# A change to a kernel

A Trainium2 kernel in Tile. Each change is traced through the code before it is run; then its result is given, and at the end why.

## The inputs

From the reference program:

~~~python
kernel_name = 'mk_recurrent_d2_jaxref_r4_5bc175'
~~~

The reference program's inputs, by name, type and shape:

~~~text
L0_attn_x: float32 [4, 1024, 256]
L0_attn_Wz: float32 [256, 256]
L0_attn_bz: float32 [256]
L0_attn_Wh: float32 [256, 256]
L0_attn_bh: float32 [256]
L0_ffn_gate_weight: float32 [16, 256]
L0_ffn_e_bias: float32 [16]
L0_ffn_gate_proj: float32 [16, 128, 256]
L0_ffn_up_proj: float32 [16, 128, 256]
L0_ffn_down_proj: float32 [16, 256, 128]
L1_attn_theta: float32 [16, 16]
L1_attn_W_c: float32 [256, 256]
L1_attn_b_c: float32 [256]
L1_ffn_router_w: float32 [16, 256]
L1_ffn_correction_bias: float32 [16]
L1_ffn_gate_w: float32 [16, 256, 64]
L1_ffn_up_w: float32 [16, 256, 64]
L1_ffn_down_w: float32 [16, 64, 256]
L1_ffn_shared_gate_w: float32 [512, 256]
L1_ffn_shared_up_w: float32 [512, 256]
L1_ffn_shared_down_w: float32 [256, 512]
~~~

## The kernel

This version passes the check below. Parts that the changes do not touch are left out, as marked.

~~~python
from contextlib import ExitStack, contextmanager
import concourse.bass as bass
from concourse.bass_types import dram_disjoint_views
import concourse.tile as tile
from concourse import mybir
from concourse.masks import make_identity
from concourse._compat import with_exitstack
F32 = mybir.dt.float32
F16 = mybir.dt.float16
I32 = mybir.dt.int32
AF = mybir.ActivationFunctionType
ALU = mybir.AluOpType
AX = mybir.AxisListType
P = 128
B, S, D = 4, 1024, 256
NT = S // P
KC = D // P
TB = 512
NQ = S // TB
NS = TB // P
XB, GB, QB, OB = 8, 4, 3, 3
E, G = 16, 4
TOPK = 4
GROUPS = ((0, 1), (2, 3))
HALVES = (((0, 0), (0, 1), (1, 0)), ((1, 1), (2, 0), (2, 1), (3, 0), (3, 1)))
QUAD = 4
I1 = 64
INFO = 5
WE = 3 * D
WE1 = 2 * D
def slot_tiles(n):
    return -(-(n * TOPK // P + E - 1) // QUAD) * QUAD
EPS = 1e-5
BIG = 1e30
TWO_PI_NORMED = (6.28125, 0.0019353071795864769)
TWO_PI_ANY = (6.28125, 0.00193500518798828125, 3.0199159819567e-07)
INV_2PI = 0.15915494309189535
MARK = P / 2 + 0.5
SETTLED = 3.0
PIECE = 1.0
PAIR, ATTEND, SHARE, ROUTED = 0.81, 1.4, 2.6, 0.64
INDIRECT = 1.27
CLEAR = 18.0
LANDING = 8.0
MAGIC = 12582912.0
HALF_PI = 1.5707963267948966
# ... lines 47 to 65 left out
):
    nc = tc.nc
    const = ctx.enter_context(tc.tile_pool(name="const", bufs=1))
    wpool = ctx.enter_context(tc.tile_pool(name="wpool", bufs=1))
    xpool = ctx.enter_context(tc.tile_pool(name="xpool", bufs=1))
    work = ctx.enter_context(tc.tile_pool(name="work", bufs=2))
    small = ctx.enter_context(tc.tile_pool(name="small", bufs=2))
    psum = ctx.enter_context(tc.tile_pool(name="psum", bufs=2, space=bass.MemoryType.PSUM))
    side = ["mm"]
    def bank(tag, bufs):
        tag = side[0] if tag == "side" else tag
        return psum.tile([P, 512], F32, tag=tag, name=tag, bufs=bufs)
    def halves(dram, b):
        return dram[b].rearrange("(c p) d -> p c d", p=P)
    def load_half(dram, b, q, tag="x", bufs=XB):
        width = D + INFO if tag == "x" else D
        t = xpool.tile([P, NS, width], F32, tag=tag, name=f"{tag}_half", bufs=bufs)
        nc.sync.dma_start(out=t[:, :, 0:D], in_=halves(dram, b)[:, q * NS : (q + 1) * NS, :])
        return t[:, :, 0:D]
    x1 = nc.dram_tensor("x1", (B, S, D), F32).ap()
    hs = {part: load_half(x, *part) for part in HALVES[0]}
    r0w_sb = const.tile([P, KC, E], F32, tag="r0w", name="r0w_sb")
    nc.sync.dma_start(out=r0w_sb, in_=r0w)
    r0b_sb = const.tile([P, E], F32, tag="r0b", name="r0b_sb")
    nc.sync.dma_start(out=r0b_sb, in_=r0b.partition_broadcast(P))
    wzh_sb = const.tile([P, KC, 2 * D], F32, tag="wzh", name="wzh_sb")
    nc.sync.dma_start(out=wzh_sb, in_=wzh)
    bzh_sb = const.tile([P, 2 * KC], F32, tag="bzh", name="bzh_sb")
    nc.sync.dma_start(out=bzh_sb, in_=b_zh)
    th_sb = const.tile([P, KC], F32, tag="theta", name="th_sb")
    nc.sync.dma_start(out=th_sb, in_=theta)
    wc_sb = const.tile([P, KC, D], F32, tag="wc", name="wc_sb")
    nc.sync.dma_start(out=wc_sb, in_=wc)
    bc_sb = const.tile([P, D], F32, tag="bc", name="bc_sb")
    nc.sync.dma_start(out=bc_sb, in_=bc.partition_broadcast(P))
    r1w_sb = const.tile([P, KC, E], F32, tag="r1w", name="r1w_sb")
    nc.sync.dma_start(out=r1w_sb, in_=r1w)
    r1b_sb = const.tile([P, E], F32, tag="r1b", name="r1b_sb")
    nc.sync.dma_start(out=r1b_sb, in_=r1b.partition_broadcast(P))
    ident = const.tile([P, P], F32, tag="ident", name="ident")
    make_identity(nc, ident)
    runs = {}
    for n in (G, E):
        m = const.tile([P, max(2 * NT, *(len(h) * NS for h in HALVES)), n], F32, tag=f"run{n}", name=f"run{n}")
        nc.gpsimd.memset(m, 1.0)
        nc.gpsimd.memset(m[:, :, 0:1], 0.0)
        runs[n] = m
    ones = const.tile([P, P], F32, tag="ones", name="ones")
    nc.gpsimd.memset(ones, 1.0)
    before_ = const.tile([P, P], F32, tag="before", name="before_")
    nc.gpsimd.memset(before_, 1.0)
    nc.gpsimd.affine_select(
        out=before_, in_=before_, compare_op=ALU.is_gt, fill=0.0, base=0, pattern=[[1, P]], channel_multiplier=-1
    )
    NU = slot_tiles(B * S)
    count0 = const.tile([P, NU], F32, tag="count0", name="count0")
    nc.gpsimd.iota(count0, [[1, NU]], base=0, channel_multiplier=0, allow_small_or_imprecise_dtypes=True)
    slot_no = const.tile([P, NU], F32, tag="slot_no", name="slot_no")
    nc.gpsimd.iota(slot_no, [[P, NU]], base=0, channel_multiplier=1, allow_small_or_imprecise_dtypes=True)
    result0 = const.tile([P, B * NT], F32, tag="result0", name="result0")
    nc.gpsimd.iota(
        result0, [[P * TOPK, B * NT]], base=0, channel_multiplier=TOPK, allow_small_or_imprecise_dtypes=True
    )
    half_pi = const.tile([P, 1], F32, tag="half_pi", name="half_pi")
    nc.gpsimd.memset(half_pi, HALF_PI)
    hb_sb = const.tile([P, 2 * KC], F32, tag="hb", name="hb_sb")
    nc.vector.tensor_scalar(hb_sb, bzh_sb, 0.5, None, ALU.mult)
    b21_sb = const.tile([P, 2 * KC], F32, tag="b21", name="b21_sb")
    nc.vector.tensor_scalar(b21_sb, bzh_sb, 2.0, 1.0, ALU.mult, ALU.add)
    half = const.tile([P, 1], F32, tag="half", name="half")
    nc.gpsimd.memset(half, 0.5)
    def cos_reduced(dst, src, tmp, parts):
        nc.vector.tensor_scalar(tmp, src, INV_2PI, MAGIC, ALU.mult, ALU.add)
        yield
        nc.vector.tensor_scalar(tmp, tmp, MAGIC, None, ALU.subtract)
        yield
        at = src
        for part in parts:
            nc.vector.scalar_tensor_tensor(dst, tmp, -part, at, ALU.mult, ALU.add)
            at = dst
            yield
        nc.vector.scalar_tensor_tensor(dst, dst, -1.0, dst, ALU.mult, ALU.max)
    def latest(engine):
        return next(i for i in reversed(nc.cur_bb.bb.instructions) if i.engine == engine)
    def norm_transposed(parts, xnT, tag, by_vector=()):
        n = len(parts) * NS
        mv = small.tile([P, n, 2], F32, tag="mv", name="mv")
        for i, (q, src, dst) in enumerate(parts):
            stats = small.tile([P, NS, 6], F32, tag="stats", name="stats")
            for c in range(NS):
                nc.vector.bn_stats(stats[:, c, :], src[:, c, :])
                nc.vector.bn_aggr(mv[:, i * NS + c, :], stats[:, c, :])
                if c % 2:
                    yield PIECE
        va = small.tile([P, n], F32, tag="va", name="va")
        nc.vector.tensor_scalar(va, mv[:, :, 1], EPS, None, ALU.add)
        y = small.tile([P, n], F32, tag="rstd", name="rstd")
        bits = y.bitcast(I32)
        nc.vector.tensor_scalar(bits, va.bitcast(I32), 1, None, ALU.arith_shift_right)
        nc.vector.tensor_scalar(bits, bits, -1.0, float(0x5F3759DF), ALU.mult, ALU.add)
        t = small.tile([P, n], F32, tag="newton", name="newton", bufs=1)
        for _ in range(3):
            nc.vector.tensor_tensor(t, y, y, ALU.mult)
            nc.vector.scalar_tensor_tensor(t, t, -0.5, va, ALU.mult, ALU.mult)
            nc.vector.scalar_tensor_tensor(y, t, 1.5, y, ALU.add, ALU.mult)
        shift = small.tile([P, n], F32, tag="shift", name="shift")
        nc.vector.scalar_tensor_tensor(shift, mv[:, :, 0], -1.0, y, ALU.mult, ALU.mult)
        yield PIECE
        for i, (q, src, dst) in enumerate(parts):
            for s in range(NS):
                c = i * NS + s
                if q in by_vector:
                    nc.vector.tensor_scalar(
                        dst[:, s, 0:D], src[:, s, :], y[:, c : c + 1], shift[:, c : c + 1], ALU.mult, ALU.add
                    )
                else:
                    nc.scalar.activation(
                        dst[:, s, 0:D], src[:, s, :], AF.Identity, bias=shift[:, c : c + 1], scale=y[:, c : c + 1]
                    )
                if s % 2:
                    yield PIECE
            yield SETTLED
            for kc in range(KC):
                tp = bank(tag, 2)
                for s in range(NS):
                    nc.tensor.transpose(tp[:, s * P : (s + 1) * P], dst[:, s, kc * P : (kc + 1) * P], ident)
                if kc == 0:
                    nc.vector.tensor_copy(xnT[:, kc, q * TB : (q + 1) * TB], tp)
                else:
                    nc.scalar.copy(xnT[:, kc, q * TB : (q + 1) * TB], tp)
                yield PIECE
    def transposed_tile():
        return work.tile([P, KC, S], F32, tag="xnT", name="xnT", bufs=3)
    def chosen(v, least, quota, n):
        nt = v.shape[1]
        shape = [P, nt, n]
        flat = "p t n -> p (t n)"
        gt = small.tile(shape, F32, tag=f"gt{n}", name=f"gt{n}", bufs=1)
        nc.vector.tensor_tensor(gt, v, least.to_broadcast(shape), ALU.is_gt)
        eq = small.tile(shape, F32, tag=f"eq{n}", name=f"eq{n}", bufs=1)
# ... lines 206 to 208 left out
        above = small.tile([P, nt, 1], F32, tag="above", name="above", bufs=1)
        nc.vector.tensor_reduce(above, gt, AX.X, ALU.add)
        place = small.tile(shape, F32, tag=f"place{n}", name=f"place{n}", bufs=1)
# ... lines 212 to 222 left out
    def two_of_four(v, tag):
# ... lines 224 to 226 left out
        hi = small.tile([P, 2 * m], F32, tag=f"hi{tag}", name=f"hi{tag}", bufs=1)
        lo = small.tile([P, 2 * m], F32, tag=f"lo{tag}", name=f"lo{tag}", bufs=1)
# ... lines 229 to 232 left out
        first = small.tile([P, m], F32, tag=f"first{tag}", name=f"first{tag}", bufs=1)
        second = small.tile([P, m], F32, tag=f"second{tag}", name=f"second{tag}", bufs=1)
        rest = small.tile([P, m], F32, tag=f"rest{tag}", name=f"rest{tag}", bufs=1)
# ... lines 236 to 240 left out
    def logits(lg, at, xnT, rw, tiles=range(NT)):
        for at, c in zip(range(at, 512, E), tiles):
            for kc in range(KC):
                nc.tensor.matmul(
                    lg[:, at : at + E],
                    lhsT=xnT[:, kc, c * P : (c + 1) * P],
                    rhs=rw[:, kc, :],
                    start=(kc == 0),
                    stop=(kc == KC - 1),
                )
        spent(len(tiles) * 0.44)
    def route(lg, nt, rb, masked_low):
        shape = [P, nt, E]
        flat = "p t e -> p (t e)"
        sc = small.tile(shape, F32, tag="sc", name="sc", bufs=1)
        nc.scalar.activation(sc.rearrange(flat), lg[:, 0 : nt * E], AF.Tanh, scale=0.5)
        nc.vector.tensor_scalar(sc, sc, 0.5, 0.5, ALU.mult, ALU.add)
        sb = small.tile(shape, F32, tag="sb", name="sb", bufs=1)
# ... lines 259 to 262 left out
        gs = small.tile([P, nt, G], F32, tag="gs", name="gs", bufs=1)
# ... lines 264 to 275 left out
        if masked_low:
            pen = small.tile([P, nt, G], F32, tag="pen", name="pen", bufs=1)
# ... lines 278 to 282 left out
        top = small.tile([P, nt, 8], F32, tag="top", name="top", bufs=1)
# ... lines 284 to 290 left out
    def normalized(comb):
        nt = comb.shape[1]
        den = small.tile([P, nt, 1], F32, tag="cden", name="cden", bufs=1)
        nc.vector.tensor_reduce(den, comb, AX.X, ALU.add)
        nc.vector.tensor_scalar(den, den, 2.0, 2e-20, ALU.mult, ALU.add)
        nc.vector.reciprocal(den, den)
        nc.vector.tensor_tensor(comb, comb, den.to_broadcast([P, nt, E]), ALU.mult)
        return comb
    def places(em, g, step, tag):
        nt = em.shape[1]
        nu = slot_tiles(nt * P)
        shape = [P, nt, E]
# ... lines 303 to 309 left out
        tot = small.tile([P, E, nt], F32, tag=f"eq{E}", name="tot", bufs=1)
        nc.vector.tensor_copy(tot.rearrange("p e t -> p t e"), in_tile)
        upto = small.tile([P, E, nt], F32, tag=f"place{E}", name="upto", bufs=1)
# ... lines 313 to 320 left out
        ends = small.tile([P, E + 1], F32, tag="ends", name="ends", bufs=1)
# ... lines 322 to 324 left out
        tiles = small.tile([P, E], F32, tag="tiles", name="tiles", bufs=1)
# ... lines 326 to 329 left out
        last = small.tile([P, E], F32, tag="last", name="last", bufs=1)
        nc.vector.tensor_tensor_scan(last, ones[:, 0:E], tiles, 0.0, ALU.mult, ALU.add)
        base = small.tile([P, E, 1], F32, tag="base", name="base", bufs=1)
# ... lines 333 to 336 left out
        nc.vector.tensor_tensor(upto, upto, tot, ALU.subtract)
        nc.vector.tensor_tensor(upto, upto, base.to_broadcast([P, E, nt]), ALU.add)
        pos = small.tile(shape, F32, tag=f"eq{E}", name="pos", bufs=1)
        nc.vector.tensor_tensor(
# ... lines 341 to 345 left out
        top = small.tile([P, nt, 8], F32, tag=f"slot{g % 2}", name="slot", bufs=1)
        for c in range(nt):
            nc.vector.max(top[:, c, :], pos[:, c, :])
            if c % NT == NT - 1:
                yield PIECE
        mark = top[:, :, 0:TOPK]
        yield PIECE
        rest = small.tile([P, nt, TOPK], F32, tag="ptile", name="ptile", bufs=1)
        nc.vector.tensor_scalar(rest, mark, 1.0 / P, MAGIC, ALU.mult, ALU.add)
        nc.vector.tensor_scalar(rest, rest, MAGIC, 1.0 - QUAD * P, ALU.subtract, ALU.mult)
        nc.vector.scalar_tensor_tensor(rest, mark, float(QUAD), rest, ALU.mult, ALU.add)
        quad = small.tile([P, nt, TOPK], F32, tag="pin", name="pin", bufs=1)
        nc.vector.tensor_scalar(quad, mark, 1.0 / (QUAD * P), 0.5 / QUAD - 0.75, ALU.mult, ALU.add)
        nc.vector.tensor_scalar(quad, quad, MAGIC, None, ALU.add)
        nc.vector.tensor_scalar(quad, quad, MAGIC, float(QUAD * P - QUAD), ALU.subtract, ALU.mult)
        row = small.tile([P, nt, TOPK], I32, tag=f"row{g}", name="row", bufs=1)
        nc.vector.scalar_tensor_tensor(row, quad, QUAD * P - 1.0 - QUAD * MARK, rest, ALU.add, ALU.add)
        expert = small.tile([1, nu, 1], F32, tag="expert", name="expert", bufs=1)
        for t in range(0, nu, 16):
            n = min(16, nu - t)
            done = small.tile([1, n, E], F32, tag="wide", name="done", bufs=1)
            nc.vector.tensor_tensor(
                done,
                last[0:1, :].unsqueeze(1).to_broadcast([1, n, E]),
                count0[0:1, t : t + n].unsqueeze(2).to_broadcast([1, n, E]),
                ALU.is_le,
            )
            nc.vector.tensor_reduce(expert[:, t : t + n, :], done, AX.X, ALU.add)
        of_tile = small.tile([1, nu], I32, tag=f"of_tile{g}", name="of_tile", bufs=1)
        nc.vector.tensor_scalar(of_tile, expert[:, :, 0], float(E - 1), float(step), ALU.min, ALU.mult)
        return row, top, of_tile
    def weights_by_slot(comb, top, pos, g):
        nt = comb.shape[1]
        w = small.tile([P, nt, TOPK], F32, tag=f"wk{g}", name="wk", bufs=1)
        for i in range(0, nt, NS):
            ts = slice(i, i + NS)
            shape = [P, NS, TOPK, E]
            yield PIECE
            hit = small.tile(shape, F32, tag="wide", name="hit", bufs=1)
            nc.vector.tensor_tensor(
                hit,
                pos[:, ts, :].unsqueeze(2).to_broadcast(shape),
                top[:, ts, 0:TOPK].unsqueeze(3).to_broadcast(shape),
                ALU.is_equal,
            )
            yield PIECE
            nc.vector.tensor_tensor(hit, hit, comb[:, ts, :].unsqueeze(2).to_broadcast(shape), ALU.mult)
            nc.vector.tensor_reduce(w[:, ts, :].unsqueeze(3), hit, AX.X, ALU.add)
        return w
    def twice_silu(dst, t, v):
        nc.scalar.activation(t, v, AF.Tanh, scale=0.5)
        nc.vector.scalar_tensor_tensor(dst, t, 1.0, v, ALU.add, ALU.mult)
    def offset(table, engine, u, cache, most):
        if u not in cache:
            n = min(8, table.shape[1] - u)
            _, values = nc.values_load_multi_w_load_instructions(
                table[0:1, u : u + n],
# ... lines 403 to 409 left out
        return cache[u]
    G1 = len(GROUPS)
    NSLOT = [slot_tiles(len(h) * TB) for h in HALVES] + [slot_tiles(len(s) * S) for s in GROUPS]
    rows_in = [
        nc.dram_tensor(f"rows_in{g}", (n * P, D + INFO if g >= G1 else D), F32).ap() for g, n in enumerate(NSLOT)
    ]
    rows_out = [nc.dram_tensor(f"rows_out{g}", (n * P, D), F32).ap() for g, n in enumerate(NSLOT[:G1])]
    results = [
        nc.dram_tensor(f"results{g}", (B * S * TOPK + n * P, D), F32).ap() for g, n in enumerate(NSLOT[G1:])
    ]
    hidden_rows = nc.dram_tensor("hidden_rows", (B, S, D), F32).ap()
    def by_quads(rows):
        return rows.rearrange("(n p i) d -> n p i d", p=P, i=QUAD)
    def gru(xnT, b, tags, beside=False):
        hT = work.tile([P, KC, S], F32, tag="big_a", name="hT", bufs=1)
        def scanned(q):
            cols = slice(q * TB, (q + 1) * TB)
            for c in range(KC):
                pk, pp = bank(tags[0], 2), bank(tags[1], 2)
                for ps, c0 in ((pk, c * P), (pp, D + c * P)):
                    for kc in range(KC):
                        nc.tensor.matmul(
                            ps,
                            lhsT=wzh_sb[:, kc, c0 : c0 + P],
                            rhs=xnT[:, kc, cols],
                            start=(kc == 0),
                            stop=(kc == KC - 1),
                        )
                spent(3.5)
                yield PIECE
                two = xpool.tile([P, 2, TB], F32, tag="g", name="two", bufs=GB)
                co, v1 = two[:, 0, :], two[:, 1, :]
                if beside:
                    tg = work.tile([P, TB], F32, tag="t", name="tg", bufs=1)
                else:
                    tg = work.tile([P, TB], F32, tag="act", name="tg", bufs=4)
                nc.scalar.activation(co, pk, AF.Tanh, bias=hb_sb[:, c : c + 1], scale=0.5)
                nc.scalar.activation(tg, pp, AF.Tanh, bias=hb_sb[:, KC + c : KC + c + 1], scale=0.5)
                yield PIECE
                nc.scalar.activation(v1, pp, AF.Identity, bias=b21_sb[:, KC + c : KC + c + 1], scale=2.0)
                nc.scalar.activation(co, co, AF.Identity, bias=half, scale=-0.5)
                yield PIECE
                nc.vector.scalar_tensor_tensor(tg, tg, 1.0, v1, ALU.add, ALU.max)
                nc.vector.scalar_tensor_tensor(tg, co, 1.0, tg, ALU.subtract, ALU.mult)
                yield PIECE
                before = -1.0 if q == 0 else hT[:, c, q * TB - 1 : q * TB]
                nc.vector.tensor_tensor_scan(hT[:, c, cols], co, tg, before, ALU.mult, ALU.add)
                yield PIECE
        def as_rows(q):
            if beside:
                hr = xpool.tile([P, NS, D], F32, tag="g", name="hr", bufs=GB)
            else:
                hr = work.tile([P, NS, D], F32, tag="o", name="hr", bufs=OB)
            for s0 in range(0, NS, 2):
                tp = bank(tags[s0 // 2 % 2], 2)
                for s in (s0, s0 + 1):
                    t = q * NS + s
                    for kc in range(KC):
                        at = (s - s0) * D + kc * P
                        nc.tensor.transpose(tp[:, at : at + P], hT[:, kc, t * P : (t + 1) * P], ident)
                nc.scalar.copy(hr[:, s0 : s0 + 2, :].rearrange("p s d -> p (s d)"), tp)
                yield PIECE
            nc.scalar.dma_start(out=halves(hidden_rows, b)[:, q * NS : (q + 1) * NS, :], in_=hr)
        yield from scanned(0)
        for q in range(1, NQ):
            yield from scanned(q)
            yield from as_rows(q - 1)
        yield SETTLED
        yield from as_rows(NQ - 1)
    clock, pool_free = [0.0], [0.0]
    def spent(us):
        clock[0] += us
    def indirect(n):
        pool_free[0] = max(pool_free[0], clock[0]) + n * INDIRECT
        return pool_free[0]
    def scattered(views, tokens, row, c0):
        indirect(len(views))
        for i, view in enumerate(views):
            s, k = divmod(i, TOPK)
            nc.gpsimd.indirect_dma_start(
                out=view,
                out_offset=bass.IndirectOffsetOnAxis(ap=row[:, c0 + s, k : k + 1], axis=0),
                in_=tokens[:, s, :],
                in_offset=None,
            )
    def dispatch(g, tokens, row):
        n = NS * TOPK
        views = dram_disjoint_views(rows_in[g], len(tokens) * n)
        for i, t in enumerate(tokens):
            scattered(views[i * n : (i + 1) * n], t, row, i * NS)
    def experts(groups, of_tiles, w_sb, we, hid, store, target=None, begin=None, end=None):
        per = QUAD // 2
        quads = [(i, g, q) for i, g in enumerate(groups) for q in range(NSLOT[g] // QUAD)]
        n = len(quads) * per
        width = rows_in[groups[0]].shape[1]
        offsets, loaded, made, targets = [{} for _ in groups], {}, {}, {}
        def expert(t):
            i, _, q = quads[t // QUAD]
            return offset(of_tiles[i], mybir.EngineType.PE, q * QUAD + t % QUAD, offsets[i], (E - 1) * we)
        def load(at):
            if at >= len(quads):
                return
            _, g, q = quads[at]
            if q == 0 and begin:
                begin(g)
            xs = work.tile([P, QUAD, D + INFO], F32, tag="q", name="xs", bufs=QB)
            xs = xs.rearrange("p i d -> p (i d)")[:, 0 : QUAD * width].rearrange("p (i d) -> p i d", d=width)
            engine = nc.scalar if g >= G1 else nc.sync
            engine.dma_start(out=xs, in_=by_quads(rows_in[g])[q])
            loaded[at] = xs
        def turn(j):
            xs = loaded[j // per]
            tp = bank("tp", 2)
            for i in range(2):
                for kc in range(KC):
                    at = (i * KC + kc) * P
                    nc.tensor.transpose(
                        tp[:, at : at + P], xs[:, j % per * 2 + i, kc * P : (kc + 1) * P], ident
                    )
            xT = work.tile([P, 2, KC, P], F32, tag="act", name="xT", bufs=4)
            nc.scalar.copy(xT.rearrange("p i k t -> p (i k t)"), tp)
            return xT
        def hidden(j, xT):
# ... lines 533 to 544 left out
            sg = work.tile([P, 2, hid], F32, tag="sg", name="sg0", bufs=4)
            h = work.tile([P, 2, hid], F32, tag="act", name="h0", bufs=4)
# ... lines 547 to 549 left out
        def turn_hidden(h):
            tp = bank("tp", 2)
            for i in range(2):
                nc.tensor.transpose(tp[0:hid, i * P : (i + 1) * P], h[:, i, :], ident)
            hT = work.tile([P, 2 * P], F32, tag="sg", name="hT0", bufs=4)
            nc.scalar.copy(hT[0:hid, :], tp[0:hid, 0 : 2 * P])
            return hT
        def down(j, hT):
# ... lines 558 to 566 left out
            if j % per == 0:
                made[j // per] = work.tile([P, QUAD, D], F32, tag="o", name="o", bufs=OB)
# ... lines 569 to 582 left out
        for j in range(-2, n + 1):
# ... lines 584 to 589 left out
            if 0 <= j < n:
                hT[j] = turn_hidden(h.pop(j))
                if j % per == per - 1:
                    at = j // per
                    xs = loaded.pop(at)
                    if target:
                        with tc.issue_after(latest(mybir.EngineType.DVE)):
                            targets[at] = target(quads[at][2], xs)
                    load(at + 3)
            yield
# ... lines 600 to 602 left out
    def experts0():
        def store(g, q, o, _):
            nc.scalar.dma_start(out=by_quads(rows_out[g])[q], in_=o)
        return experts(range(G1), [r[2] for r in routed], w0_sb, WE, P, store, end=stored.add)
    def gathered(r, g, row, c):
        for k in range(TOPK):
            nc.gpsimd.indirect_dma_start(
                out=r[:, k, :],
                out_offset=None,
                in_=rows_out[g],
                in_offset=bass.IndirectOffsetOnAxis(ap=row[:, c, k : k + 1], axis=0),
            )
        return indirect(TOPK) + LANDING
    def silu_twice_rows(y):
        for s in range(0, NS, 2):
            t = work.tile([P, 2, D], F32, tag="t", name="t", bufs=1)
            twice_silu(y[:, s : s + 2, :], t, y[:, s : s + 2, :])
            yield PIECE
    AHEAD = 2
    LAG = 3
    def lagged(pieces):
        ahead, late = [], []
        def next_second():
            ready, second = ahead.pop(0)
            while clock[0] < ready:
                yield PIECE
            if late:
                late.pop()()
            last = yield from second()
            if last:
                late.append(last)
        for first, second in pieces:
            ahead.append((first(), second))
            yield PIECE
            if len(ahead) > LAG:
                yield from next_second()
        while ahead:
# ... lines 640 to 642 left out
    def gated0(g, row, w):
        def piece(i, b, q, s):
            c = i * NS + s
            at = {}
            def first():
                if s == 0:
                    half0[i] = (
                        load_half(x, b, q, "g", GB),
                        load_half(hidden_rows, b, q, "g", GB),
                        xpool.tile([P, NS, D + INFO], F32, tag="x", name="y", bufs=XB)[:, :, 0:D],
                    )
                at["r"] = r = xpool.tile([P, TOPK, D + INFO], F32, tag="x", name="r", bufs=XB)[:, :, 0:D]
                return gathered(r, g, row, c)
            def second():
                xs, hr, y = half0[i]
                r = at["r"]
                nc.vector.tensor_scalar(y[:, s, :], r[:, 0, :], w[:, c, 0:1], None, ALU.mult)
                for k in range(1, TOPK):
                    nc.vector.scalar_tensor_tensor(
                        y[:, s, :], r[:, k, :], w[:, c, k : k + 1], y[:, s, :], ALU.mult, ALU.add
                    )
                yield PIECE
                if s == NS - 1:
                    yield from silu_twice_rows(y)
                    nc.vector.scalar_tensor_tensor(y, y, -0.25, hr, ALU.mult, ALU.mult)
                    yield PIECE
                    nc.vector.tensor_tensor(xs, xs, y, ALU.add)
                    x1_halves[b].append((xs, y))
                    return lambda: nc.sync.dma_start(
                        out=halves(x1, b)[:, q * NS : (q + 1) * NS, :], in_=xs
                    )
            return first, second
        half0 = {}
        yield from lagged(piece(i, b, q, s) for i, (b, q) in enumerate(HALVES[g]) for s in range(NS))
    def normed0(g, hs, xnTs):
        lg = bank("acc", 2)
        for b in dict(HALVES[g]):
            if b not in xnTs:
                xnTs[b] = transposed_tile()
            parts = [(q, hs[b, q], hs[b, q]) for a, q in HALVES[g] if a == b]
            yield from norm_transposed(parts, xnTs[b], "mm", by_vector=(1,) if g == 0 else ())
        for i, (b, q) in enumerate(HALVES[g]):
            logits(lg, i * NS * E, xnTs[b], r0w_sb, range(q * NS, (q + 1) * NS))
        return lg
    def routed0(g, hs, lg):
        em, comb = yield from route(lg, len(HALVES[g]) * NS, r0b_sb, False)
        row, top, of_tile = yield from places(em, g, WE, "mm")
        dispatch(g, [hs[part] for part in HALVES[g]], row)
        with tc.issue_after(latest(mybir.EngineType.DVE)):
            w = all_of(weights_by_slot(normalized(comb), top, em, g))
        return row, w, of_tile
    def cleared(g, part, parts):
        n = NSLOT[g] // parts
        a = rows_in[g].rearrange("(p m) d -> p m d", p=P)[:, part * n : (part + 1) * n]
        nc.sync.dma_start(out=a, in_=zeros[:, 0 : a.shape[2]].unsqueeze(1).to_broadcast(a.shape))
    def all_of(steps):
        try:
            while True:
                next(steps)
        except StopIteration as end:
            return end.value
    def together(*steps):
        while not all(other.done for other in steps):
            clock[0] += PIECE
            for other in steps:
                other.advance(clock[0])
    @contextmanager
    def behind():
        with ExitStack() as stack:
            engines = mybir.EngineType
            for engine in (engines.PE, engines.DVE, engines.Activation, engines.SP, engines.Pool):
                stack.enter_context(tc.issue_after(latest(engine)))
            yield
    class Beside:
        def __init__(self, steps, pace=1.0):
            self.steps, self.due, self.done, self.pace = iter(steps), None, False, pace
        def advance(self, now):
            if self.due is None:
                self.due = now
            while not self.done and self.due <= now:
                pause = next(self.steps, None)
                if pause is None:
                    self.done = True
                else:
                    self.due = max(self.due, now - PIECE) + pause * self.pace
        def finish(self):
            self.done = True
            return all_of(self.steps)
    def run(steps, us, beside=(), until=None):
        for i, _ in enumerate(steps, 1):
            clock[0] += us
            for other in beside:
                with behind():
                    other.advance(clock[0])
            if i == until:
                break
    normed = nc.dram_tensor("normed", (B, S, D), F32).ap()
    normedT = nc.dram_tensor("normedT", (B, P, KC * S), F32).ap()
    attended = nc.dram_tensor("attended", (B, S, D), F32).ap()
    shared = nc.dram_tensor("shared", (B, S, D), F32).ap()
    em1 = small.tile([P, B * NT, E], F32, tag="em1", name="em1", bufs=1)
    comb1 = small.tile([P, B * NT, E], F32, tag="comb1", name="comb1", bufs=1)
    x1_halves = {b: [] for b in range(B)}
    def route1(b, tag):
        xnT = transposed_tile()
        for q in range(NQ):
            while len(x1_halves[b]) <= q:
                yield PIECE
            src, dst = x1_halves[b][q]
            yield from norm_transposed([(q, src, dst)], xnT, tag)
            nc.sync.dma_start(out=halves(normed, b)[:, q * NS : (q + 1) * NS, :], in_=dst)
        if b >= 2:
            nc.sync.dma_start(out=normedT[b], in_=xnT.rearrange("p k s -> p (k s)"))
        lg = bank(tag, 2)
        logits(lg, 0, xnT, r1w_sb)
        yield SETTLED
        if b < 2:
# ... lines 760 to 764 left out
    def tiles_of(h):
        return slice(GROUPS[h][0] * NT, (GROUPS[h][-1] + 1) * NT)
    def places1(h):
        placed1.append((yield from places(em1[:, tiles_of(h), :], G1 + h, WE1, "tp")))
    def dispatch1(h):
        while not clearing.done:
            yield PIECE
        row, top, _ = placed1[h]
        pieces = [(b, q) for b in GROUPS[h] for q in range(NQ)]
        n = NS * TOPK
        views = dram_disjoint_views(rows_in[G1 + h], len(pieces) * n)
        tokens = {}
        for i in range(-AHEAD, len(pieces)):
            if i + AHEAD < len(pieces):
                j = i + AHEAD
                tokens[j] = t = xpool.tile([P, NS, D + INFO], F32, tag="x", name="t_half", bufs=XB)
                ts = slice(j * NS, (j + 1) * NS)
                b, q = pieces[j]
                nc.gpsimd.dma_start(out=t[:, :, 0:D], in_=halves(normed, b)[:, q * NS : (q + 1) * NS, :])
                nc.gpsimd.tensor_copy(t[:, :, D : D + TOPK], top[:, ts, 0:TOPK])
                nc.gpsimd.tensor_copy(t[:, :, D + TOPK], result0[:, ts])
            if i >= 0:
                scattered(views[i * n : (i + 1) * n], tokens.pop(i), row, i * NS)
                while clock[0] < pool_free[0] - n * INDIRECT:
                    yield PIECE
        dispatched.add(h)
    def weights1():
        for h in range(len(GROUPS)):
            while h not in dispatched:
                yield PIECE
            ts = tiles_of(h)
            weights.append((yield from weights_by_slot(comb1[:, ts, :], placed1[h][1], em1[:, ts, :], G1 + h)))
    def prep1(b, tag):
        if b < 2:
            while b not in turned:
                yield PIECE
            xnT = turned[b]
        else:
            while b not in routed_done:
                yield PIECE
            xnT = transposed_tile()
            nc.sync.dma_start(out=xnT.rearrange("p k s -> p (k s)"), in_=normedT[b])
            there = clock[0] + LANDING
            while clock[0] < there:
                yield PIECE
        if b == 1:
            projT = [work.tile([P, QUAD, D + INFO], F32, tag="q", name="projT", bufs=QB) for _ in range(KC)]
            projT = [t.rearrange("p i d -> p (i d)")[:, 0:S] for t in projT]
        else:
            projT = work.tile([P, KC, S], F32, tag="big_a", name="projT", bufs=1)
            projT = [projT[:, kc, :] for kc in range(KC)]
        for kc in range(KC):
            for cols in (slice(0, TB), slice(TB, S)):
                k = work.tile([P, TB], F32, tag="t", name="k", bufs=1)
# ... lines 819 to 827 left out
        val = [xpool.tile([P, NS, D + INFO], F32, tag="x", name="val", bufs=XB)[:, :, 0:D] for _ in range(NQ)]
# ... lines 829 to 843 left out
    def attend(b):
        _, projT, val = ready[b]
        den = small.tile([P, 2, NT, NQ], F32, tag="den", name="den")
        nc.vector.memset(den, 0.0)
        rden = small.tile([P, NT], F32, tag="rden", name="rden")
        blocks, beyond = [], []
        def finish(q):
            ts = slice(q * NS, (q + 1) * NS)
            nc.vector.tensor_reduce(rden[:, ts], den[:, :, ts, :].rearrange("p w t q -> p t w q"), AX.XY, ALU.add)
            nc.vector.reciprocal(rden[:, ts], rden[:, ts])
            for s in range(NS):
                sv = blocks[q][:, s, :]
                c = q * NS + s
                nc.vector.scalar_tensor_tensor(sv, sv, rden[:, c : c + 1], bc_sb, ALU.mult, ALU.add)
            if b < B - 1:
                nc.sync.dma_start(out=halves(attended, b)[:, q * NS : (q + 1) * NS, :], in_=blocks[q])
            else:
                kept.append(blocks[q])
        def tile_of(q, t):
            ps = bank("mm", 2)
            if q == 1 and t < NS:
                done = [e[:, t * P : (t + 1) * P] for e in beyond]
            elif t // NS == q:
                i = t % NS
                done = [e[:, i * P : (i + 1) * P] for e in own[0:i]]
            else:
                done = []
            at = len(done) * P
            if at < TB:
                for kc in range(KC):
                    nc.tensor.matmul(
                        ps[:, at:TB],
                        lhsT=projT[kc][:, t * P : (t + 1) * P],
                        rhs=projT[kc][:, q * TB + at : (q + 1) * TB],
                        start=(kc == 0),
                        stop=(kc == KC - 1),
                    )
            for i, e in enumerate(done):
                nc.tensor.transpose(ps[:, i * P : (i + 1) * P], e, ident)
            kept_for_later = q == 0 and t >= NS
            es = work.tile([P, TB], F32, tag="sg" if kept_for_later else "act", name="es", bufs=4)
            if at:
                nc.scalar.activation(
                    es[:, 0:at], ps[:, 0:at], AF.Identity, accum_out=den[:, 1, t, q : q + 1]
                )
            if at < TB:
                nc.scalar.activation(
                    es[:, at:TB], ps[:, at:TB], AF.Exp, scale=0.25, accum_out=den[:, 0, t, q : q + 1]
                )
            if kept_for_later:
                beyond.append(es)
            elif t // NS == q:
                own.append(es)
            return es
        for q in range(NQ):
            av = [bank("acc", 2) for _ in range(NS // 2)]
            own = []
            def gather(t, es):
                for s in range(NS):
                    nc.tensor.matmul(
                        av[s // 2][:, (s % 2) * D : (s % 2 + 1) * D],
                        lhsT=es[:, s * P : (s + 1) * P],
                        rhs=val[t // NS][:, t % NS, :],
                        start=(t == 0 and s % 2 == 0),
                        stop=(t == NT - 1),
                        skip_group_check=True,
                    )
# ... lines 911 to 921 left out
            sv = work.tile([P, NS, D], F32, tag="o", name="sv", bufs=OB)
            for s in range(0, NS, 2):
                to = sv[:, s : s + 2, :].rearrange("p s d -> p (s d)")
                if s == 0:
                    nc.vector.tensor_copy(to, av[s // 2])
                else:
                    nc.scalar.copy(to, av[s // 2])
            blocks.append(sv)
            yield
        finish(1)
    NSH = 512 // P
    shared_done, kept = set(), []
    def share(b):
        xnT = ready[b][0]
        for q in range(NQ):
            xr = xnT[:, :, q * TB : (q + 1) * TB]
            ys = [bank("acc", 2) for _ in range(NS // 2)]
            def hidden(j):
# ... lines 940 to 949 left out
                sg = work.tile([P, TB], F32, tag="sg", name="sg", bufs=4)
                h = work.tile([P, TB], F32, tag="act", name="act", bufs=4)
# ... lines 952 to 954 left out
            def down(j, h):
                for s in range(NS):
                    nc.tensor.matmul(
                        ys[s // 2][:, (s % 2) * D : (s % 2 + 1) * D],
                        lhsT=h[:, s * P : (s + 1) * P],
                        rhs=ds1_sb[:, j, :],
                        start=(j == 0 and s % 2 == 0),
                        stop=(j == NSH - 1),
                        skip_group_check=True,
                    )
# ... lines 965 to 970 left out
                last = (j, h)
                yield
            down(*last)
            o = work.tile([P, NS, D], F32, tag="o", name="ysh", bufs=OB)
            for s in range(0, NS, 2):
                nc.scalar.mul(o[:, s : s + 2, :].rearrange("p s d -> p (s d)"), ys[s // 2], 0.5)
            nc.scalar.dma_start(out=halves(shared, b)[:, q * NS : (q + 1) * NS, :], in_=o)
            shared_done.add((b, q))
            yield
    def experts1():
        views = [dram_disjoint_views(r, n) for r, n in zip(results, NSLOT[G1:])]
        def target(q, xs):
            info = xs[:, :, D:]
            own = slot_no[:, q * QUAD : (q + 1) * QUAD]
            nc.vector.scalar_tensor_tensor(
                info[:, :, 0:TOPK],
                info[:, :, 0:TOPK],
                -MARK,
                own.unsqueeze(2).to_broadcast([P, QUAD, TOPK]),
                ALU.add,
                ALU.is_gt,
            )
            to_row = small.tile([P, QUAD, 1], F32, tag="to_row", name="to_row", bufs=1)
            nc.vector.tensor_reduce(to_row, info, AX.X, ALU.add)
            dest = small.tile([P, QUAD], I32, tag="dest", name="dest", bufs=6)
            nc.vector.scalar_tensor_tensor(dest, own, float(B * S * TOPK), to_row[:, :, 0], ALU.add, ALU.min)
            return dest
        def store(g, q, o, dest):
            indirect(QUAD)
            for i in range(QUAD):
                nc.gpsimd.indirect_dma_start(
                    out=views[g - G1][QUAD * q + i],
                    out_offset=bass.IndirectOffsetOnAxis(ap=dest[:, i : i + 1], axis=0),
                    in_=o[:, i, :],
                    in_offset=None,
                )
        def begin(g):
            until(lambda: g - G1 in dispatched, routing, weighing)
        def end(g):
            stored1[g - G1] = max(clock[0], pool_free[0]) + LANDING
        of_tiles = [of_tile for _, _, of_tile in placed1]
        return experts(range(G1, 2 * G1), of_tiles, we1_sb, WE1, P // 2, store, target, begin, end)
    def gated1(b):
        h = next(h for h, bs in enumerate(GROUPS) if b in bs)
        while h not in stored1 or clock[0] < stored1[h]:
            yield PIECE
        w = weights[h]
        chosen_results = results[h][0 : B * S * TOPK].rearrange("(c p k) d -> c p k d", p=P, k=TOPK)
        def piece(q, s):
            c = (b - GROUPS[h][0]) * NT + q * NS + s
            at = {}
            def first():
                if s == 0:
                    half1[q] = load_half(shared, b, q), None if b == B - 1 else load_half(attended, b, q, "g", GB)
                at["r"] = r = xpool.tile([P, TOPK, D + INFO], F32, tag="x", name="r", bufs=XB)[:, :, 0:D]
                nc.sync.dma_start(out=r, in_=chosen_results[c])
                return clock[0] + LANDING
            def second():
                y, av = half1[q]
                r = at["r"]
                for k in range(TOPK):
                    nc.vector.scalar_tensor_tensor(
                        y[:, s, :], r[:, k, :], w[:, c, k : k + 1], y[:, s, :], ALU.mult, ALU.add
                    )
                yield PIECE
                if s == NS - 1:
                    xs = load_half(x1, b, q, "g", GB)
                    yield from silu_twice_rows(y)
                    if b < B - 1:
                        yield from finish(q, xs, y, av)
                    else:
                        waiting.append((q, xs, y))
            return first, second
        def finish(q, xs, y, av):
            nc.vector.scalar_tensor_tensor(y, y, 0.5, av, ALU.mult, ALU.mult)
            yield PIECE
            nc.vector.tensor_tensor(xs, xs, y, ALU.add)
            nc.sync.dma_start(out=halves(out, b)[:, q * NS : (q + 1) * NS, :], in_=xs)
        waiting = []
        half1 = {}
        for q in range(NQ):
            while (b, q) not in shared_done:
                yield PIECE
            yield from lagged(piece(q, s) for s in range(NS))
        for q, xs, y in waiting:
            while len(kept) <= q:
                yield PIECE
            yield from finish(q, xs, y, kept[q])
    zeros = const.tile([P, D + INFO], F32, tag="zeros", name="zeros")
    nc.gpsimd.memset(zeros, 0.0)
    nc.gpsimd.memset(zeros[:, D + TOPK :], BIG)
    w0_sb = wpool.tile([P, E * WE], F32, tag="w", name="w0_sb")
    stored, routed_done = set(), set()
    cleared(0, 0, 1)
    for part in HALVES[1]:
        hs[part] = load_half(x, *part)
    for i in range(4):
        cols = slice(i * 4 * WE, (i + 1) * 4 * WE)
        nc.sync.dma_start(out=w0_sb[:, cols], in_=w0[:, cols])
    cleared(1, 0, 1)
    routed, xnTs = [], {}
    for g in range(len(HALVES)):
        products = all_of(normed0(g, hs, xnTs))
        multiplied = latest(mybir.EngineType.PE)
        routed.append(all_of(routed0(g, hs, products)))
        with ExitStack() as stack:
            if g == 0:
                stack.enter_context(tc.issue_after(multiplied))
                stack.enter_context(tc.issue_after(latest(mybir.EngineType.DVE)))
            for b in (0,) if g == 0 else (1, 2):
                all_of(gru(xnTs[b], b, ("gu", "acc")))
    cth_tmp = const.tile([P, KC], F32, tag="cth_tmp", name="cth_tmp")
    cth = const.tile([P, KC], F32, tag="cth", name="cth")
    for _ in cos_reduced(cth, th_sb, cth_tmp, TWO_PI_ANY):
        pass
    nc.scalar.activation(cth, cth, AF.Sin, bias=half_pi, scale=-1.0)
    pool_free[0] = clock[0] + len(HALVES[1]) * NS * TOPK * INDIRECT
    def combine0(g):
        while g not in stored:
            yield PIECE
        yield from gated0(g, *routed[g][0:2])
    def routes1(bs, tag):
        for b in bs:
            while b and 1 not in stored:
                yield PIECE
            yield from route1(b, tag)
            routed_done.add(b)
    def clears(parts):
        for g in (G1, G1 + 1):
            for i in range(parts):
                cleared(g, i, parts)
                yield CLEAR
    def then(*steps):
        for g in steps:
            yield from g
    def until(ready, *beside):
        while not ready():
            clock[0] += PIECE
            for other in beside:
                with behind():
                    other.advance(clock[0])
    ready, turned, placed1, weights, dispatched, stored1 = {}, {}, [], [], set(), {}
    clearing = Beside(clears(10))
    combined = Beside(then(gru(xnTs[3], 3, ("side", "side"), True), *(combine0(g) for g in range(len(HALVES)))))
    routing = Beside(
        then(
            *(step for h, bs in enumerate(GROUPS) for step in (routes1(bs, "side"), places1(h))),
            *(dispatch1(h) for h in range(len(GROUPS))),
        )
    )
# ... lines 1121 to 1125 left out
    w1_sb = wpool.tile([P, E * WE], F32, tag="w", name="w1_sb")
    s1_sb = w1_sb[:, 0 : 6 * 512].rearrange("p (w k n) -> p w k n", w=3, k=KC)
    nc.sync.dma_start(out=s1_sb[:, 0:2], in_=gus1w)
    ds1_sb = s1_sb[:, 2].rearrange("p k (a d) -> p (k a) d", d=D)
    nc.sync.dma_start(out=ds1_sb, in_=ds1w)
    we1_sb = w1_sb[:, 6 * 512 : 6 * 512 + E * WE1]
    nc.sync.dma_start(out=we1_sb, in_=w1)
    combined.pace = routing.pace = 0.7
    weighing = Beside(weights1())
    others = [clearing, combined, routing, weighing]
    for b in range(3):
        preparing = Beside(prep1(b + 1, "gu")) if b < 2 else Beside(())
        run(attend(b), ATTEND, [*others, preparing])
        run(share(b), SHARE, [*others, preparing])
        together(preparing)
    until(lambda: len(placed1) == len(GROUPS), *others)
    preparing = Beside(prep1(3, "gu"))
    gating = Beside(then(*(gated1(b) for b in range(B))), 1.7)
# ... lines 1144 to 1150 left out
def _rows(a):
    return a.reshape(-1, P, *a.shape[1:]).swapaxes(0, 1)
def _laid_out(i, np):
    L0, L1 = "L0_ffn_", "L1_ffn_"
# ... lines 1155 to 1189 left out
def kernel(**inputs):
# ... lines 1191 to 1195 left out
    for name, a in _laid_out({k: np.asarray(v) for k, v in inputs.items()}, np).items():
        a = np.ascontiguousarray(a)
        arrays[f"in_{name}_dram"] = a
        args.append(
            nc.dram_tensor(f"in_{name}_dram", a.shape, mybir.dt.from_np(a.dtype), kind="ExternalInput").ap()
        )
    args.append(nc.dram_tensor("out_dram", (B, S, D), F32, kind="ExternalOutput").ap())
# ... lines 1203 to 1207 left out
~~~

## The check

Each version is built for the chip and then run in the instruction-level simulator with its race detector on. The run must end, and the outputs must be finite and agree with the reference within bounds. A version can fail by a data race, a semaphore race, a deadlock, NaN or inf, wrong values, a read of memory that it has not written, or a refusal by the build. The simulator fills memory that was never written with NaN and refuses most reads of bytes that still belong to an earlier tile. Tile gives a tile its slot at its first write; tiles of one tag take their slots in the order in which the code first writes them, while other ready work may be reordered; a deadlock over slots is found when the kernel is built.

## Change 1, to the kernel above

~~~diff
--- before.py
+++ after.py
@@ -23,6 +23,7 @@
 TOPK = 4
 GROUPS = ((0, 1), (2, 3))
 HALVES = (((0, 0), (0, 1), (1, 0)), ((1, 1), (2, 0), (2, 1), (3, 0), (3, 1)))
+ZROWS = 4
 QUAD = 4
 I1 = 64
 INFO = 5
@@ -75,14 +76,18 @@
     def bank(tag, bufs):
         tag = side[0] if tag == "side" else tag
         return psum.tile([P, 512], F32, tag=tag, name=tag, bufs=bufs)
-    def halves(dram, b):
-        return dram[b].rearrange("(c p) d -> p c d", p=P)
+    def block(dram, b, q):
+        if len(dram.shape) == 4:
+            return dram[b, q].rearrange("p (c d) -> p c d", c=NS)
+        return dram[b].rearrange("(c p) d -> p c d", p=P)[:, q * NS : (q + 1) * NS, :]
+    def own_rows(name):
+        return nc.dram_tensor(name, (B, NQ, P, NS * D), F32).ap()
     def load_half(dram, b, q, tag="x", bufs=XB):
         width = D + INFO if tag == "x" else D
         t = xpool.tile([P, NS, width], F32, tag=tag, name=f"{tag}_half", bufs=bufs)
-        nc.sync.dma_start(out=t[:, :, 0:D], in_=halves(dram, b)[:, q * NS : (q + 1) * NS, :])
+        nc.sync.dma_start(out=t[:, :, 0:D], in_=block(dram, b, q))
         return t[:, :, 0:D]
-    x1 = nc.dram_tensor("x1", (B, S, D), F32).ap()
+    x1 = own_rows("x1")
     hs = {part: load_half(x, *part) for part in HALVES[0]}
     r0w_sb = const.tile([P, KC, E], F32, tag="r0w", name="r0w_sb")
     nc.sync.dma_start(out=r0w_sb, in_=r0w)
@@ -417,7 +422,7 @@
     results = [
         nc.dram_tensor(f"results{g}", (B * S * TOPK + n * P, D), F32).ap() for g, n in enumerate(NSLOT[G1:])
     ]
-    hidden_rows = nc.dram_tensor("hidden_rows", (B, S, D), F32).ap()
+    hidden_rows = own_rows("hidden_rows")
     def by_quads(rows):
         return rows.rearrange("(n p i) d -> n p i d", p=P, i=QUAD)
     def gru(xnT, b, tags, beside=False):
@@ -469,7 +474,7 @@
                         nc.tensor.transpose(tp[:, at : at + P], hT[:, kc, t * P : (t + 1) * P], ident)
                 nc.scalar.copy(hr[:, s0 : s0 + 2, :].rearrange("p s d -> p (s d)"), tp)
                 yield PIECE
-            nc.scalar.dma_start(out=halves(hidden_rows, b)[:, q * NS : (q + 1) * NS, :], in_=hr)
+            nc.scalar.dma_start(out=block(hidden_rows, b, q), in_=hr)
         yield from scanned(0)
         for q in range(1, NQ):
             yield from scanned(q)
@@ -669,7 +674,7 @@
                     nc.vector.tensor_tensor(xs, xs, y, ALU.add)
                     x1_halves[b].append((xs, y))
                     return lambda: nc.sync.dma_start(
-                        out=halves(x1, b)[:, q * NS : (q + 1) * NS, :], in_=xs
+                        out=block(x1, b, q), in_=xs
                     )
             return first, second
         half0 = {}
@@ -694,7 +699,9 @@
     def cleared(g, part, parts):
         n = NSLOT[g] // parts
         a = rows_in[g].rearrange("(p m) d -> p m d", p=P)[:, part * n : (part + 1) * n]
-        nc.sync.dma_start(out=a, in_=zeros[:, 0 : a.shape[2]].unsqueeze(1).to_broadcast(a.shape))
+        source = (zeros1 if g >= G1 else zeros0).rearrange("p z d -> p (z d)")
+        rows = a.rearrange("p (m z) d -> p m (z d)", z=ZROWS)
+        nc.sync.dma_start(out=rows, in_=source.unsqueeze(1).to_broadcast(rows.shape))
     def all_of(steps):
         try:
             while True:
@@ -736,10 +743,10 @@
                     other.advance(clock[0])
             if i == until:
                 break
-    normed = nc.dram_tensor("normed", (B, S, D), F32).ap()
+    normed = own_rows("normed")
     normedT = nc.dram_tensor("normedT", (B, P, KC * S), F32).ap()
-    attended = nc.dram_tensor("attended", (B, S, D), F32).ap()
-    shared = nc.dram_tensor("shared", (B, S, D), F32).ap()
+    attended = own_rows("attended")
+    shared = own_rows("shared")
     em1 = small.tile([P, B * NT, E], F32, tag="em1", name="em1", bufs=1)
     comb1 = small.tile([P, B * NT, E], F32, tag="comb1", name="comb1", bufs=1)
     x1_halves = {b: [] for b in range(B)}
@@ -750,7 +757,7 @@
                 yield PIECE
             src, dst = x1_halves[b][q]
             yield from norm_transposed([(q, src, dst)], xnT, tag)
-            nc.sync.dma_start(out=halves(normed, b)[:, q * NS : (q + 1) * NS, :], in_=dst)
+            nc.sync.dma_start(out=block(normed, b, q), in_=dst)
         if b >= 2:
             nc.sync.dma_start(out=normedT[b], in_=xnT.rearrange("p k s -> p (k s)"))
         lg = bank(tag, 2)
@@ -780,7 +787,7 @@
                 tokens[j] = t = xpool.tile([P, NS, D + INFO], F32, tag="x", name="t_half", bufs=XB)
                 ts = slice(j * NS, (j + 1) * NS)
                 b, q = pieces[j]
-                nc.gpsimd.dma_start(out=t[:, :, 0:D], in_=halves(normed, b)[:, q * NS : (q + 1) * NS, :])
+                nc.gpsimd.dma_start(out=t[:, :, 0:D], in_=block(normed, b, q))
                 nc.gpsimd.tensor_copy(t[:, :, D : D + TOPK], top[:, ts, 0:TOPK])
                 nc.gpsimd.tensor_copy(t[:, :, D + TOPK], result0[:, ts])
             if i >= 0:
@@ -856,7 +863,7 @@
                 c = q * NS + s
                 nc.vector.scalar_tensor_tensor(sv, sv, rden[:, c : c + 1], bc_sb, ALU.mult, ALU.add)
             if b < B - 1:
-                nc.sync.dma_start(out=halves(attended, b)[:, q * NS : (q + 1) * NS, :], in_=blocks[q])
+                nc.sync.dma_start(out=block(attended, b, q), in_=blocks[q])
             else:
                 kept.append(blocks[q])
         def tile_of(q, t):
@@ -974,7 +981,7 @@
             o = work.tile([P, NS, D], F32, tag="o", name="ysh", bufs=OB)
             for s in range(0, NS, 2):
                 nc.scalar.mul(o[:, s : s + 2, :].rearrange("p s d -> p (s d)"), ys[s // 2], 0.5)
-            nc.scalar.dma_start(out=halves(shared, b)[:, q * NS : (q + 1) * NS, :], in_=o)
+            nc.scalar.dma_start(out=block(shared, b, q), in_=o)
             shared_done.add((b, q))
             yield
     def experts1():
@@ -1045,7 +1052,7 @@
             nc.vector.scalar_tensor_tensor(y, y, 0.5, av, ALU.mult, ALU.mult)
             yield PIECE
             nc.vector.tensor_tensor(xs, xs, y, ALU.add)
-            nc.sync.dma_start(out=halves(out, b)[:, q * NS : (q + 1) * NS, :], in_=xs)
+            nc.sync.dma_start(out=block(out, b, q), in_=xs)
         waiting = []
         half1 = {}
         for q in range(NQ):
@@ -1056,9 +1063,12 @@
             while len(kept) <= q:
                 yield PIECE
             yield from finish(q, xs, y, kept[q])
-    zeros = const.tile([P, D + INFO], F32, tag="zeros", name="zeros")
-    nc.gpsimd.memset(zeros, 0.0)
-    nc.gpsimd.memset(zeros[:, D + TOPK :], BIG)
+    zeros0 = work.tile([P, QUAD, D + INFO], F32, tag="q", name="zeros0", bufs=QB)
+    zeros0 = zeros0.rearrange("p z d -> p (z d)")[:, 0 : ZROWS * D].rearrange("p (z d) -> p z d", z=ZROWS)
+    nc.gpsimd.memset(zeros0, 0.0)
+    zeros1 = const.tile([P, ZROWS, D + INFO], F32, tag="zeros", name="zeros1")
+    nc.gpsimd.memset(zeros1, 0.0)
+    nc.gpsimd.memset(zeros1[:, :, D + TOPK :], BIG)
     w0_sb = wpool.tile([P, E * WE], F32, tag="w", name="w0_sb")
     stored, routed_done = set(), set()
     cleared(0, 0, 1)
~~~

### Trace

1. The hunks in order.
- `ZROWS = 4` is new.
- `halves` becomes `block`, and `own_rows` makes DRAM tensors of shape (4, 2, 128, 1024). `load_half`, `x1`, `hidden_rows`, `normed`, `attended` and `shared` use them.
- The stores and loads in `as_rows`, `gated0`, `route1`, `dispatch1`, `attend`, `share` and `gated1` go through `block`.
- `cleared` writes blocks of four rows from `zeros0` or `zeros1`.
- `zeros` (const, 1044 B) becomes `zeros0` (tag "q", QB = 3) and `zeros1` (const, [128, 4, 261] F32).

2. Does `block` give every writer and reader of a tensor the same addresses? For a 4-D tensor, `dram[b, q].rearrange("p (c d) -> p c d", c=NS)` is [128, 4, 256], the shape of the tile views. Element (p, c, d) sits at p*1024 + c*256 + d.
- `x1` is written through `out=block(x1, b, q)` and read by `load_half(x1, b, q, "g", GB)`.
- `normed` is written in `route1` and read in `dispatch1`. `hidden_rows` is written in `as_rows` and read in `gated0`'s `first`. `shared` and `attended` are read by `load_half` in `gated1`.
- `x` is indexed and `out` declared as (B, S, D), so the 3-D branch reproduces the old slice.
- The layout is a permutation private to each tensor, so values are kept.

3. Do the clear shapes divide? `slot_tiles(1536)`: 48 + 15 = 63, rounded up to 64. For 2560: 80 + 15 = 95, giving 96. For 2048: 64 + 15 = 79, giving 80. So NSLOT = [64, 96, 80, 80].
- `cleared(0, 0, 1)`: n = 64, rows [128, 16, 1024]. `cleared(1, 0, 1)`: n = 96, rows [128, 24, 1024].
- `clears(10)`: n = 8, rows [128, 2, 1044]. Part 0 covers m 0..7, part 5 covers 40..47, and part 9 covers 72..79.
- z and d merge because a row's width is its stride. The source is 1024 or 1044 elements with a broadcast middle dim, and only the source repeats. The Trainium skill allows a DMA source to repeat while a destination must not.

4. Are the cleared values the same? `zeros0` is filled over all 1024 viewed elements. `zeros1[:, :, D + TOPK :]` sets column 260 of each of the four rows to BIG, as the one-row tile did. For g >= G1 the source has width 261, so BIG falls on column 260 of each row. Both memsets are GpSimd writes to SBUF, which is legal.

5. Does `zeros0` in tag "q" block the tag? It is the first "q" tile written, and its readers are `cleared(0, 0, 1)` and `cleared(1, 0, 1)`, both issued before any expert load. The first two `xs` loads can take the other slots and the third waits for the clears. The clears wait on the memset and never on an `xs`. No cycle forms, and no later call has g < G1, so nothing reads the slot after it is released.

6. Does the larger const tile fit? `zeros1` is 4*261*4 = 4176 B per partition against 1044 before, growth 3132 B. The pools all stay open together. Bytes per partition:
- const: r0w 128, r0b 64, wzh 4096, bzh 16, theta 8, wc 2048, bc 1024, r1w 128, r1b 64, ident 512, run4 320, run16 1280, ones 512, before 512, count0 576, slot_no 576, result0 128, half_pi, hb, b21, half and the two cth tiles 56, zeros1 4176. Sum 16224.
- wpool: 16*768*4 = 49152.
- xpool: x 8*4176 = 33408, g 4*4096 = 16384.
- work: xnT 24576, big_a 8192, act 8192, t 2048, o 12288, q 12528, sg 8192. Sum 76016.
- These four pools come to 191184.

7. The small pool, with nt at most 20:
- norm tiles (mv 128, stats 192, va 64, rstd 64, newton 32, shift 64): 544.
- gt16, eq16, place16: 3840. gt4, eq4, place4: 960. above 80.
- sc 1280, sb 1280, gs 320, pen 128 (nt taken as 8), top 640, cden 80: 3728.
- ends, tiles, last, base: 260. slot0 512, slot1 640. ptile 320, pin 320.
- row0..3 1024, expert 384, wide 1024, of_tile0..3 1280, wk0..3 1024.
- em1 and comb1 4096, den 256, rden 64, to_row 16, dest 96.
- The sum is 20468, without `two_of_four`. The running total is 191184 + 20468 = 211652.

8. `two_of_four` declares hi and lo of [P, 2*m] and first, second and rest of [P, m]: 7*m*4 = 28m bytes per tag. The lines that set m are left out. Its name and `gs` of [P, nt, G] point to the best two of each group of four experts, so m = nt*G = 80 and 2240 B. The total is then 213892. If it is also called on group scores with m = 20, another 560 B brings 214452. Tiles in other omitted lines of `route` and `chosen` could only add.

9. The limit: the Trainium skill's SBUF page gives 224 KiB active less a 16 KiB descriptor scratch, about 208 KiB usable. The old kernel on the same count is 213892 - 3132 = 210760 (211320 with the second call), which fits with 1.6 to 2.2 KiB left. That agrees with its passing. The new total exceeds the limit by 900 to 1460 B. It would fit only if m were below 48, since (212992 - 211652)/28 = 47.9, or if `kernel`, partly left out, sets a smaller scratch. Placing `zeros0` in "q" saves a second growth but not this one.

10. Weighing: the DRAM layouts, clear shapes and tag order close cleanly. The one open fault is space. The 3132 B of growth is larger than the room the old kernel leaves on this count, and such an overflow would be met at build before anything runs. The residual doubt is the unseen m and the exact reserve. The forecast is a refusal for lack of SBUF, held with moderate confidence.

Verdict before the run: the build refuses it (chance of passing: 45 in 100).

### Result

The version was refused by the build.

~~~text
ValueError: Not enough space for pool "small" with 22.9375 kb per partition, max_allocated=0 in MemoryType.SB. There was 20.78125 kb per partition left
  Pool allocated at kernel.py:73
  line 1214, in kernel: two_layer_kernel(tc, *args)
~~~

## Trying a fix

Steps 6 and 9 found this: `zeros1` overfills SBUF. Pool "small" needs 22.9375 kb and 20.78125 is left, 2208 B short. Halving `zeros1` saves 2080 B with 32-byte padding; cutting `NU` from 144 to 96, the largest printed use, supplies 384 B more.

~~~diff
--- before.py
+++ after.py
@@ -123,5 +123,5 @@
         out=before_, in_=before_, compare_op=ALU.is_gt, fill=0.0, base=0, pattern=[[1, P]], channel_multiplier=-1
     )
-    NU = slot_tiles(B * S)
+    NU = slot_tiles(max(len(h) for h in HALVES) * TB)
     count0 = const.tile([P, NU], F32, tag="count0", name="count0")
     nc.gpsimd.iota(count0, [[1, NU]], base=0, channel_multiplier=0, allow_small_or_imprecise_dtypes=True)
@@ -700,6 +700,7 @@
         n = NSLOT[g] // parts
         a = rows_in[g].rearrange("(p m) d -> p m d", p=P)[:, part * n : (part + 1) * n]
-        source = (zeros1 if g >= G1 else zeros0).rearrange("p z d -> p (z d)")
-        rows = a.rearrange("p (m z) d -> p m (z d)", z=ZROWS)
+        block_rows = zeros1 if g >= G1 else zeros0
+        source = block_rows.rearrange("p z d -> p (z d)")
+        rows = a.rearrange("p (m z) d -> p m (z d)", z=block_rows.shape[1])
         nc.sync.dma_start(out=rows, in_=source.unsqueeze(1).to_broadcast(rows.shape))
     def all_of(steps):
@@ -1067,5 +1068,5 @@
     zeros0 = zeros0.rearrange("p z d -> p (z d)")[:, 0 : ZROWS * D].rearrange("p (z d) -> p z d", z=ZROWS)
     nc.gpsimd.memset(zeros0, 0.0)
-    zeros1 = const.tile([P, ZROWS, D + INFO], F32, tag="zeros", name="zeros1")
+    zeros1 = const.tile([P, ZROWS // 2, D + INFO], F32, tag="zeros", name="zeros1")
     nc.gpsimd.memset(zeros1, 0.0)
     nc.gpsimd.memset(zeros1[:, :, D + TOPK :], BIG)
~~~

The two cuts free 2464 B against a shortfall of 2208 B, leaving 256 B. Layer-1 clears become [128, 4, 522] and still cover eight rows per partition; layer-0 clears keep four-row blocks. `count0` is read to 96 and `slot_no` to 80. The risks are an unprinted use of `NU` and a slot or race fault that the space error hid. Both look small beside the closed arithmetic. Chance of passing: 87 in 100.

The patched version passed the check.

The run confirms that the patched version fits, builds and gives right values in the simulator; it was not run on a chip. The patch cures the fault for the check. By its count both cuts are needed, but neither was run alone. It gives up part of the change: layer-1 clears write two-row blocks. That no left-out line uses more of `NU` was a guess that the pass supports.

## Why change 1 failed

All the SBUF pools are open together, and `small` is the pool that finds the space gone. `zeros1` in `const`, with `bufs=1`, adds its whole width to that total. The old one-row `zeros` kept the total within the limit: without the 3132 B of growth about 24412 B would be left, roughly 924 B more than `small` wants. The DRAM layouts of `block` and `own_rows` play no part in the refusal.

On a chip. The build refuses this version, so no program exists and nothing reaches a chip.

The trace in hindsight. Steps 6 to 9 decided it, by the right cause. Step 9's "exceeds the limit by 900 to 1460 B" is false: the shortfall is 2208 B. Its "1.6 to 2.2 KiB left" for the old kernel is too generous: about 924 B was left. "It would fit only if m were below 48" inherits the same low count. Step 7's printed tiles plus step 8's 2240 B give 22708 B for `small`, against 23488 B in the message; padding and unseen tiles were not counted. Step 6's 191184 B for the four earlier pools is low as well: with about 212,800 B usable, the 21280 B left means that they took about 191,500 B, a few hundred bytes more. Step 8 rested on left-out lines of `two_of_four` and guessed m = 80. The pass of the patched version bears out the DRAM layouts, the slot of `zeros0` in tag "q" and the four-row clears of layer 0. Four-row clears of layer 1 were never run.

To carry over. When a change widens the largest tile of a tag in an SBUF pool, add the growth times the tag's `bufs` to the total of all open pools, allowing for padding and tiles not seen. This kernel had under 1 KiB spare, so a growth of 3132 B was refused, at the last SBUF pool opened.
